# DLRM interaction and top MLP kernel: deeper gather ring and split lookahead, late table splitting by steps, rescheduled last two tiles, smaller DMA scratch

A Trainium2 kernel in raw Bass, reviewed for correctness before it was run.

## The reference

~~~python
import numpy as np
import jax
import jax.numpy as jnp
def _softmax(x, axis=-1):
    return jax.nn.softmax(x, axis=axis)
def _gelu(x):
    return jax.nn.gelu(x, approximate=True)
def _silu(x):
    return jax.nn.silu(x)
def _sigmoid(x):
    return jax.nn.sigmoid(x)
def _layernorm(x, axis=-1, eps=1e-05):
    m = jnp.mean(x, axis=axis, keepdims=True)
    v = jnp.var(x, axis=axis, keepdims=True)
    return (x - m) / jnp.sqrt(v + eps)
def _scatter_add(tgt, idx, src, axis=0):
    return tgt.at[idx].add(src)
def _segment_sum(src, seg, n):
    return jax.ops.segment_sum(src, seg, n)
kernel_name = 'mk_dlrm_tower_d1_rec_r8_b8615d'
def setup_inputs(seed: int=0):
    np.random.seed(seed)
    _w = jnp.asarray
    def _rec_inputs():
        import jax
        import jax.numpy as jnp
        _tk = jax.random.key(seed)
        ids = jnp.stack([jax.random.randint(jax.random.fold_in(_tk, 200 + f), (2048,), 0, v, jnp.int32) for f, v in enumerate([1250, 12500, 1250, 12500, 125000, 1250, 1000, 1250, 12500, 1250, 12500, 12500, 1250, 12500, 1000, 12500, 12500, 1000, 1250, 1250, 1000, 1000, 1250, 1250, 1250, 1250])], axis=1)
        tbl_0 = 0.05 * jax.random.normal(jax.random.fold_in(_tk, 500 + 0), (1250, 128), jnp.float32)
        tbl_1 = 0.05 * jax.random.normal(jax.random.fold_in(_tk, 500 + 1), (12500, 128), jnp.float32)
        tbl_2 = 0.05 * jax.random.normal(jax.random.fold_in(_tk, 500 + 2), (1250, 128), jnp.float32)
        tbl_3 = 0.05 * jax.random.normal(jax.random.fold_in(_tk, 500 + 3), (12500, 128), jnp.float32)
        tbl_4 = 0.05 * jax.random.normal(jax.random.fold_in(_tk, 500 + 4), (125000, 128), jnp.float32)
        tbl_5 = 0.05 * jax.random.normal(jax.random.fold_in(_tk, 500 + 5), (1250, 128), jnp.float32)
        tbl_6 = 0.05 * jax.random.normal(jax.random.fold_in(_tk, 500 + 6), (1000, 128), jnp.float32)
        tbl_7 = 0.05 * jax.random.normal(jax.random.fold_in(_tk, 500 + 7), (1250, 128), jnp.float32)
        tbl_8 = 0.05 * jax.random.normal(jax.random.fold_in(_tk, 500 + 8), (12500, 128), jnp.float32)
        tbl_9 = 0.05 * jax.random.normal(jax.random.fold_in(_tk, 500 + 9), (1250, 128), jnp.float32)
        tbl_10 = 0.05 * jax.random.normal(jax.random.fold_in(_tk, 500 + 10), (12500, 128), jnp.float32)
        tbl_11 = 0.05 * jax.random.normal(jax.random.fold_in(_tk, 500 + 11), (12500, 128), jnp.float32)
        tbl_12 = 0.05 * jax.random.normal(jax.random.fold_in(_tk, 500 + 12), (1250, 128), jnp.float32)
        tbl_13 = 0.05 * jax.random.normal(jax.random.fold_in(_tk, 500 + 13), (12500, 128), jnp.float32)
        tbl_14 = 0.05 * jax.random.normal(jax.random.fold_in(_tk, 500 + 14), (1000, 128), jnp.float32)
        tbl_15 = 0.05 * jax.random.normal(jax.random.fold_in(_tk, 500 + 15), (12500, 128), jnp.float32)
        tbl_16 = 0.05 * jax.random.normal(jax.random.fold_in(_tk, 500 + 16), (12500, 128), jnp.float32)
        tbl_17 = 0.05 * jax.random.normal(jax.random.fold_in(_tk, 500 + 17), (1000, 128), jnp.float32)
        tbl_18 = 0.05 * jax.random.normal(jax.random.fold_in(_tk, 500 + 18), (1250, 128), jnp.float32)
        tbl_19 = 0.05 * jax.random.normal(jax.random.fold_in(_tk, 500 + 19), (1250, 128), jnp.float32)
        tbl_20 = 0.05 * jax.random.normal(jax.random.fold_in(_tk, 500 + 20), (1000, 128), jnp.float32)
        tbl_21 = 0.05 * jax.random.normal(jax.random.fold_in(_tk, 500 + 21), (1000, 128), jnp.float32)
        tbl_22 = 0.05 * jax.random.normal(jax.random.fold_in(_tk, 500 + 22), (1250, 128), jnp.float32)
        tbl_23 = 0.05 * jax.random.normal(jax.random.fold_in(_tk, 500 + 23), (1250, 128), jnp.float32)
        tbl_24 = 0.05 * jax.random.normal(jax.random.fold_in(_tk, 500 + 24), (1250, 128), jnp.float32)
        tbl_25 = 0.05 * jax.random.normal(jax.random.fold_in(_tk, 500 + 25), (1250, 128), jnp.float32)
        _rk = jax.random.fold_in(_tk, 7)
        r_bottom_output = -0.000520686 + 1.00062 * jax.random.normal(jax.random.fold_in(_rk, 101), (2048, 128), jnp.float32)
        W_top1 = 0.0456912 * jax.random.normal(jax.random.fold_in(_tk, 801), (479, 512), jnp.float32)
        W_top2 = 0.0441942 * jax.random.normal(jax.random.fold_in(_tk, 802), (512, 256), jnp.float32)
        W_top3 = 0.0625 * jax.random.normal(jax.random.fold_in(_tk, 803), (256, 1), jnp.float32)
        b_top1 = jnp.zeros((512,), jnp.float32)
        b_top2 = jnp.zeros((256,), jnp.float32)
        return (r_bottom_output, ids, tbl_0, tbl_1, tbl_2, tbl_3, tbl_4, tbl_5, tbl_6, tbl_7, tbl_8, tbl_9, tbl_10, tbl_11, tbl_12, tbl_13, tbl_14, tbl_15, tbl_16, tbl_17, tbl_18, tbl_19, tbl_20, tbl_21, tbl_22, tbl_23, tbl_24, tbl_25, W_top1, b_top1, W_top2, b_top2, W_top3)
    r_bottom_output, ids, tbl_0, tbl_1, tbl_2, tbl_3, tbl_4, tbl_5, tbl_6, tbl_7, tbl_8, tbl_9, tbl_10, tbl_11, tbl_12, tbl_13, tbl_14, tbl_15, tbl_16, tbl_17, tbl_18, tbl_19, tbl_20, tbl_21, tbl_22, tbl_23, tbl_24, tbl_25, W_top1, b_top1, W_top2, b_top2, W_top3 = _rec_inputs()
    def _L0_rec_setup():
        import jax, jax.numpy as jnp
        import numpy as np
        NUM_FEATURES = 27
        _TRIU_I, _TRIU_J = np.triu_indices(NUM_FEATURES, k=1)
        key = jax.random.key(seed)
        k1, k2 = jax.random.split(key)
        bottom_output = jax.random.normal(k1, (2048, 128), dtype=jnp.float32)
        embeddings = jax.random.normal(k2, (2048, 26, 128), dtype=jnp.float32)
        return {'bottom_output': bottom_output, 'embeddings': embeddings}
    _L0_rec_all = _L0_rec_setup()
    _L0_rec_in = {k: v for k, v in _L0_rec_all.items() if k in ()}
    del _L0_rec_all
    return {'r_bottom_output': r_bottom_output, 'ids': ids, 'tbl_0': tbl_0, 'tbl_1': tbl_1, 'tbl_2': tbl_2, 'tbl_3': tbl_3, 'tbl_4': tbl_4, 'tbl_5': tbl_5, 'tbl_6': tbl_6, 'tbl_7': tbl_7, 'tbl_8': tbl_8, 'tbl_9': tbl_9, 'tbl_10': tbl_10, 'tbl_11': tbl_11, 'tbl_12': tbl_12, 'tbl_13': tbl_13, 'tbl_14': tbl_14, 'tbl_15': tbl_15, 'tbl_16': tbl_16, 'tbl_17': tbl_17, 'tbl_18': tbl_18, 'tbl_19': tbl_19, 'tbl_20': tbl_20, 'tbl_21': tbl_21, 'tbl_22': tbl_22, 'tbl_23': tbl_23, 'tbl_24': tbl_24, 'tbl_25': tbl_25, 'W_top1': W_top1, 'b_top1': b_top1, 'W_top2': W_top2, 'b_top2': b_top2, 'W_top3': W_top3}
def reference(r_bottom_output, ids, tbl_0, tbl_1, tbl_2, tbl_3, tbl_4, tbl_5, tbl_6, tbl_7, tbl_8, tbl_9, tbl_10, tbl_11, tbl_12, tbl_13, tbl_14, tbl_15, tbl_16, tbl_17, tbl_18, tbl_19, tbl_20, tbl_21, tbl_22, tbl_23, tbl_24, tbl_25, W_top1, b_top1, W_top2, b_top2, W_top3):
    import jax
    import jax.numpy as jnp
    def _L0_rec_ref(bottom_output, embeddings):
        import jax, jax.numpy as jnp
        import numpy as np
        NUM_FEATURES = 27
        _TRIU_I, _TRIU_J = np.triu_indices(NUM_FEATURES, k=1)
        all_emb = jnp.concatenate([bottom_output[:, None, :], embeddings], axis=1)
        gram = jnp.einsum('bfd,bgd->bfg', all_emb, all_emb)
        return gram[:, _TRIU_I, _TRIU_J]
    e = jnp.stack([tbl_0[ids[:, 0]], tbl_1[ids[:, 1]], tbl_2[ids[:, 2]], tbl_3[ids[:, 3]], tbl_4[ids[:, 4]], tbl_5[ids[:, 5]], tbl_6[ids[:, 6]], tbl_7[ids[:, 7]], tbl_8[ids[:, 8]], tbl_9[ids[:, 9]], tbl_10[ids[:, 10]], tbl_11[ids[:, 11]], tbl_12[ids[:, 12]], tbl_13[ids[:, 13]], tbl_14[ids[:, 14]], tbl_15[ids[:, 15]], tbl_16[ids[:, 16]], tbl_17[ids[:, 17]], tbl_18[ids[:, 18]], tbl_19[ids[:, 19]], tbl_20[ids[:, 20]], tbl_21[ids[:, 21]], tbl_22[ids[:, 22]], tbl_23[ids[:, 23]], tbl_24[ids[:, 24]], tbl_25[ids[:, 25]]], axis=1)
    z = _L0_rec_ref(r_bottom_output, e)
    z = z.reshape(z.shape[0], -1)
    h = jnp.concatenate([z, r_bottom_output], axis=1)
    h = jnp.maximum(h @ W_top1 + b_top1, 0.0)
    h = jnp.maximum(h @ W_top2 + b_top2, 0.0)
    y = h @ W_top3
    return y
_drawn_inputs = setup_inputs
def setup_inputs(seed=0):
    import zlib
    import numpy as np
    out = dict(_drawn_inputs(seed))
    spreads = {'b_top1': (0.0, 0.1), 'b_top2': (0.0, 0.1)}
    factors = {}
    for name, (base, spread) in spreads.items():
        noise = np.random.default_rng([zlib.crc32(name.encode()), seed]).standard_normal(out[name].shape)
        drawn = base * np.exp(spread * noise) if base else spread * noise
        out[name] = jnp.asarray(drawn.astype(out[name].dtype))
    for name, factor in factors.items():
        out[name] = (out[name] * factor).astype(out[name].dtype)
    return out
~~~

## The kernel before

This version passed the check below.

~~~python
import concourse.bass as bass
import numpy as np
from concourse import mybir
from contextlib import ExitStack
P = 128
BATCH = 2048
TILES = BATCH // P
D = 128
TABLES = 26
SLOTS = TABLES + 1
PAD = 32
NG = SLOTS - 1
HALF = SLOTS // 2
PAIRS = SLOTS * (SLOTS - 1) // 2
N1, N2 = 512, 256
C1 = N1 // P
PARTS = 2
ALWAYS = 16
SOMETIMES = 4
HOT = TABLES - ALWAYS
HOT_BASE = HOT - SOMETIMES
FOUR = 4
BLOCKS = P // PAD
TILE_COLUMNS = BLOCKS * (1 + ALWAYS // FOUR)
BOTTOM_SLOT = ALWAYS + SOMETIMES
ROWS = 128
RING = 3
TURNED = 2
EARLY = 4
XTILES = 4
WIDE = 2 * P
STAGES = 5
ONEHOTS = 5
BOTTOMS = 6
PIECE_MAX = 4
RUNS = 2
GROUPS_PER_BANK = 16
CHUNKS = [min(P, PAIRS - P * c) for c in range(-(-PAIRS // P))]
GROUPS = TILES // 2
HOTS = [HOT_BASE] + [HOT] * (GROUPS - 1)
FIRST = [sum(HOTS[:n]) for n in range(GROUPS + 1)]
LOOKUPS = [(n, u) for n in range(GROUPS) for u in range(HOTS[n])]
UNITS = []
for _t in range(TILES):
    if HOTS[_t // 2] == HOT_BASE:
        UNITS.append((_t, None))
    UNITS += [(_t, _j) for _j in range(BLOCKS)]
UNITS_OF = {b: [n for n, (t, j) in enumerate(UNITS) if BLOCKS * t + (j or 0) == b] for b in range(TILES * BLOCKS)}
JOBS = [(2 * m, 2 * m + 1) for m in range(GROUPS - 1)] + [(TILES - 2,), (TILES - 1,)]
JOB_OF = {t: (g, tiles.index(t)) for g, tiles in enumerate(JOBS) for t in tiles}
def hot_slot(u):
    return BOTTOM_SLOT + 1 + u if u < HOT_BASE else ALWAYS + u - HOT_BASE
def pieces(chunks):
    count = -(-chunks // PIECE_MAX)
    return [-(-chunks * h // count) for h in range(count + 1)]
def pick(rows):
    order = sorted(range(TABLES), key=lambda f: (rows[f], f))
    return order[:HOT], sorted(order[HOT:])
def features(hot, gathered):
    return [1 + f for f in gathered + hot[HOT_BASE:]] + [0] + [1 + f for f in hot[:HOT_BASE]]
def pair_row(a, b):
    f, g = min(a, b), max(a, b)
    return f * SLOTS - f * (f + 1) // 2 + g - f - 1
def folded_pairs():
    out = []
    for e in range(HALF, HALF + PAIRS):
        r, c = e // NG, e % NG
        if c >= HALF - r:
            out.append((HALF - r, c + 1))
        else:
            out.append((HALF + r, HALF + 1 + r + c))
    return out
def build(nc, table, rows_in, hot_ids, hot_tables, bottom_t, w1, b1, w2, row_vecs, out):
    fp32, fp32r, i16, i32 = mybir.dt.float32, mybir.dt.float32r, mybir.dt.int16, mybir.dt.int32
    ALU = mybir.AluOpType
    ACT = mybir.ActivationFunctionType
    HC = [t.shape[1] // D for t in hot_tables]
    HC_MAX = max(HC)
    PIECE = [pieces(c) for c in HC]
    FIRST_PIECE = [sum(len(p) - 1 for p in PIECE[:u]) for u in range(HOT + 1)]
    PIECE_OF = [(u, h) for u in range(HOT) for h in range(len(PIECE[u]) - 1)]
    ASKED = [(i, u, h) for i, (n, u) in enumerate(LOOKUPS) for h in range(len(PIECE[u]) - 1)]
    ASKED_AT = {(i, h): p for p, (i, u, h) in enumerate(ASKED)}
    PRODUCTS = [[PARTS * sum(HC[:u]) for u in range(h + 1)] for h in HOTS]
    SLICES = RUNS * BLOCKS * 2
    with ExitStack() as ctx:
        def sb(name, shape, dt=fp32):
            return ctx.enter_context(nc.sbuf_tensor(name, shape, dt))
        def ps(name, shape, dt=fp32):
            return ctx.enter_context(nc.psum_tensor(name, shape, dt))
        def sem(name):
            return ctx.enter_context(nc.semaphore(name))
        ident = sb("ident", [P, P])
        rows_sb = sb("rows_sb", [P, (TILES + 1) * TILE_COLUMNS], i32)
        idx = rows_sb[:, 0:TILES * TILE_COLUMNS]
        X = sb("X", [P, RING, BLOCKS, D])
        planes = sb("planes", [P, TURNED, BLOCKS, 2, D], i16)
        turned = sb("turned", [P, TURNED, 2 * BLOCKS, P], i16)
        XT = sb("XT", [P, XTILES, P, SLOTS])
        ids_wide = sb("ids_wide", [ROWS, HOT, WIDE], i16)
        row_number = sb("row_number", [P, HC_MAX], i16)
        row_value = sb("row_value", [P, HC_MAX])
        stage_sb = sb("stage_sb", [ROWS, STAGES * PIECE_MAX * D])
        stage = [stage_sb[:, PIECE_MAX * D * s:PIECE_MAX * D * (s + 1)] for s in range(STAGES)]
        tab = [sb(f"tab{u}", [ROWS, PARTS, HC[u] * D], fp32r) for u in range(HOT)]
        onehot = [sb(f"onehot{s}", [ROWS, PIECE_MAX, WIDE], fp32r) for s in range(ONEHOTS)]
        bottomT = sb("bottomT", [P, BOTTOMS, P])
        Z = sb("Z", [P, NG, PAD])
        folded = sb("folded", [P, HALF + 1, NG])
        fill_mask = sb("fill_mask", [P, HALF - 1, HALF - 1])
        w1_sb = sb("w1_sb", [P, len(CHUNKS) + 1, N1])
        w2_sb = sb("w2_sb", [P, C1, N2])
        b1_sb = sb("b1_sb", [P, C1])
        vec_sb = sb("vec_sb", [P, 2, N2])
        h1T = stage_sb[:, 0:C1 * 2 * P].rearrange("p (c s) -> p c s", c=C1)
        zt_at = [C1 * 2 * P + len(CHUNKS) * 2 * P * s for s in range(3)]
        ZT = [stage_sb[:, zt_at[s]:zt_at[s + 1]].rearrange("p (c t s) -> p c t s", t=2, s=P) for s in range(2)]
        h2 = sb("h2", [P, N2])
        y = sb("y", [P, TILES])
        xt_ps = ps("xt_ps", [P, 512])
        gram_ps = ps("gram_ps", [P, 2, 512])
        hot_ps = [ps(f"hot_ps{b}", [P, 512]) for b in range(2)]
        zt_ps = ps("zt_ps", [P, 512])
        h2_ps = ps("h2_ps", [P, 512])
        h1_ps = ps("h1_ps", [P, 512])
        rows_loaded = sem("rows_loaded")
        idx_ready = sem("idx_ready")
        gathered = [sem(f"gathered{g}") for g in range(RING)]
        ids_low_in = sem("ids_low_in")
        ids_high_in = sem("ids_high_in")
        stage_in = [sem(f"stage_in{s}") for s in range(STAGES)]
        bottom_in = [sem(f"bottom_in{s}") for s in range(BOTTOMS // 2)]
        w1_in = sem("w1_in")
        w2_in = sem("w2_in")
        b1_in = sem("b1_in")
        vecs_in = sem("vecs_in")
        ident_zero = sem("ident_zero")
        ident_ready = sem("ident_ready")
        mask_ones = sem("mask_ones")
        mask_ready = sem("mask_ready")
        rows_counted = sem("rows_counted")
        row_values = sem("row_values")
        pads_zero = sem("pads_zero")
        part0 = sem("part0")
        part1 = sem("part1")
        onehot_ready = sem("onehot_ready")
        piece_used = sem("piece_used")
        hot_full = sem("hot_full")
        hot_placed = sem("hot_placed")
        bottom_placed = sem("bottom_placed")
        planes_ready = sem("planes_ready")
        turned_in = [sem(f"turned_in{s}") for s in range(TURNED)]
        xt_moved = sem("xt_moved")
        gram_full = sem("gram_full")
        z_ready = sem("z_ready")
        folded_high = sem("folded_high")
        folded_all = sem("folded_all")
        zt_full = sem("zt_full")
        zt_moved = sem("zt_moved")
        h1_full = sem("h1_full")
        h1_moved = sem("h1_moved")
        h2_full = sem("h2_full")
        h2_moved = sem("h2_moved")
        prod_done = sem("prod_done")
        y_out = sem("y_out")
        block = ctx.enter_context(nc.Block())
        def wait(eng, s, value):
            if value > 0:
                eng.wait_ge(s, value)
        def h1_bank(g, c):
            if g < len(JOBS) - 1:
                return h1_ps[:, 2 * P * (c % 2):2 * P * (c % 2) + P * len(JOBS[g])]
            return (h1_ps, xt_ps, hot_ps[0], hot_ps[1])[c][:, 0:P]
        def slice_of(b, begin=0, end=RUNS):
            n = b // (2 * BLOCKS) + 1
            if n == GROUPS:
                return n, 0, 0
            at = RUNS * (b % (2 * BLOCKS))
            return n, PRODUCTS[n][-1] * (at + begin) // SLICES, PRODUCTS[n][-1] * (at + end) // SLICES
        def ended(b):
            n, low, high = slice_of(b)
            return [FIRST[n] + u for u in range(HOTS[n % GROUPS]) if low < PRODUCTS[n % GROUPS][u + 1] <= high]
        def pieces_ended(b):
            n, low, high = slice_of(b)
            return [ASKED_AT[FIRST[n] + u, h] for u in range(HOTS[n % GROUPS]) for h in range(len(PIECE[u]) - 1)
                    if low < PRODUCTS[n % GROUPS][u] + PARTS * PIECE[u][h + 1] <= high]
        def is_last(p):
            i, u, h = ASKED[p]
            return h == len(PIECE[u]) - 2
        def wait_bottom(eng, t):
            eng.wait_ge(bottom_in[t // 2 % 3], 16 * (t // BOTTOMS + 1))
        @block.sync
        def _(sp):
            LOW = HOT // 2
            def turn(n):
                sp.wait_ge(planes_ready, n + 1)
                wait(sp, xt_moved, n - TURNED + 1)
                sp.dma_start_transpose(turned[:, n % TURNED, :, :], planes[:, n % TURNED, :, :, :].rearrange("p k h d -> p (k h d)")
                                       ).then_inc(turned_in[n % TURNED], 16)
            def load_low_ids(n):
                if n > 0:
                    sp.wait_ge(onehot_ready, ASKED_AT[FIRST[n - 1] + LOW, 0])
                sp.dma_start(ids_wide[:, 0:LOW, :], hot_ids[n:n + 1, 0:LOW, :].to_broadcast([ROWS, LOW, WIDE])
                             ).then_inc(ids_low_in, 16)
            def load_high_ids(n):
                wait(sp, onehot_ready, ASKED_AT[FIRST[n], 0])
                sp.dma_start(ids_wide[:, LOW:HOTS[n], :],
                             hot_ids[n:n + 1, LOW:HOTS[n], :].to_broadcast([ROWS, HOTS[n] - LOW, WIDE])
                             ).then_inc(ids_high_in, 16)
            def load_piece(q):
                u, h = PIECE_OF[q]
                begin, end = PIECE[u][h], PIECE[u][h + 1]
                wait(sp, part1, q - STAGES + 1)
                sp.dma_start(stage[q % STAGES][:, 0:D * (end - begin)], hot_tables[u][:, D * begin:D * end]
                             ).then_inc(stage_in[q % STAGES], 16)
            def load_bottom(k):
                slot = k % (BOTTOMS // 2)
                if k >= BOTTOMS // 2:
                    sp.wait_ge(h1_full, C1 * (k - BOTTOMS // 2 + 1))
                    sp.wait_ge(bottom_placed, 2 * (k - BOTTOMS // 2 + 1))
                sp.dma_start(bottomT[:, 2 * slot:2 * slot + 2, :], bottom_t[:, 2 * k:2 * k + 2, :]
                             ).then_inc(bottom_in[slot], 16)
            sp.dma_start(rows_sb[:], rows_in).then_inc(rows_loaded, 16)
            load_piece(0)
            load_low_ids(0)
            for q in range(1, STAGES):
                load_piece(q)
            load_high_ids(0)
            for q in range(STAGES, FIRST_PIECE[HOT_BASE]):
                load_piece(q)
            sp.dma_start(b1_sb[:], b1).then_inc(b1_in, 16)
            load_bottom(0)
            load_low_ids(1)
            turn(0)
            turn(1)
            load_high_ids(1)
            for q in range(FIRST_PIECE[HOT_BASE], FIRST_PIECE[HOT_BASE + 1]):
                load_piece(q)
            for b in range(1, EARLY):
                for n in UNITS_OF[b]:
                    turn(n)
                for q in range(FIRST_PIECE[HOT_BASE + b], FIRST_PIECE[HOT_BASE + b + 1]):
                    load_piece(q)
            load_bottom(1)
            load_bottom(2)
            sp.dma_start(w1_sb[:], w1).then_inc(w1_in, 16)
            sp.dma_start(w2_sb[:], w2).then_inc(w2_in, 16)
            sp.dma_start(vec_sb[:], row_vecs.to_broadcast([P, 2, N2])).then_inc(vecs_in, 16)
            for b in range(EARLY, TILES * BLOCKS):
                for n in UNITS_OF[b]:
                    turn(n)
                n = b // (2 * BLOCKS)
                if b % (2 * BLOCKS) == 0 and 2 <= n + 1 < GROUPS:
                    load_low_ids(n + 1)
                if b % (2 * BLOCKS) == 2 and 2 <= n + 1 < GROUPS:
                    load_high_ids(n + 1)
                if b % (2 * BLOCKS) == 3 and BOTTOMS // 2 <= n + 1 < GROUPS:
                    load_bottom(n + 1)
            sp.wait_ge(prod_done, TILES)
            sp.dma_start(out, y[:]).then_inc(y_out, 16)
            sp.wait_ge(y_out, 16)
        @block.gpsimd
        def _(pool):
            pool.memset(ident[:], 0.0).then_inc(ident_zero, 1)
            pool.wait_ge(ident_zero, 1)
            pool.affine_select(out=ident[:], in_=ident[:], compare_op=ALU.not_equal, fill=1.0, base=0,
                               pattern=[[-1, P]], channel_multiplier=1).then_inc(ident_ready, 1)
            pool.iota(row_number[:], pattern=[[ROWS, HC_MAX]], base=0, channel_multiplier=1
                      ).then_inc(rows_counted, 1)
            pool.memset(fill_mask[:], 1.0).then_inc(mask_ones, 1)
            pool.wait_ge(mask_ones, 1)
            pool.affine_select(out=fill_mask[:], in_=fill_mask[:], compare_op=ALU.is_ge, fill=0.0,
                               base=HALF - 2, pattern=[[-1, HALF - 1], [-1, HALF - 1]], channel_multiplier=0
                               ).then_inc(mask_ready, 1)
            pool.wait_ge(idx_ready, 1)
            for n, (t, j) in enumerate(UNITS):
                wait(pool, planes_ready, n - RING + 1)
                for k in range(FOUR):
                    column = TILE_COLUMNS * t + (k if j is None else BLOCKS + FOUR * j + k)
                    pool.indirect_dma_start(X[:, n % RING, k, :], None, table,
                                            bass.IndirectOffsetOnAxis(idx[:, column:column + 1], 0)
                                            ).then_inc(gathered[n % RING], 16)
        @block.tensor
        def _(pe):
            def gram(b, run):
                t, j = b // BLOCKS, b % BLOCKS
                if run == 0:
                    pe.wait_ge(xt_moved, UNITS_OF[b][-1] + 1)
                    if j == 0:
                        pe.wait_ge(hot_placed, FIRST[t // 2 + 1])
                        pe.wait_ge(bottom_placed, t + 1)
                        wait(pe, z_ready, t)
                count = PAD // RUNS
                for pos in range(PAD * j + count * run, PAD * j + count * (run + 1)):
                    group, q = pos // 4, pos % 4
                    at = NG * (group % GROUPS_PER_BANK)
                    sample = XT[:, t % XTILES, pos, :]
                    mm = pe.matmul(gram_ps[PAD * q:PAD * q + SLOTS, group // GROUPS_PER_BANK, at:at + NG],
                                   sample, sample[:, 1:SLOTS], start=True, stop=True)
                if run == RUNS - 1:
                    mm.then_inc(gram_full, 1)
            def lookups(n, begin, end):
                for at in range(begin, end):
                    u = sum(1 for p in PRODUCTS[n][1:] if p <= at)
                    i = FIRST[n] + u
                    c, part = (at - PRODUCTS[n][u]) // PARTS, (at - PRODUCTS[n][u]) % PARTS
                    if at == PRODUCTS[n][u]:
                        wait(pe, hot_placed, i - 1)
                    h = sum(1 for begin in PIECE[u][1:] if begin <= c)
                    p = ASKED_AT[i, h]
                    if part == 0 and c == PIECE[u][h]:
                        if n < 2:
                            pe.wait_ge(part0, FIRST_PIECE[u] + h + 1)
                            pe.wait_ge(part1, FIRST_PIECE[u] + h + 1)
                        pe.wait_ge(onehot_ready, p + 1)
                    mm = pe.matmul(hot_ps[i % 2][:, 0:WIDE], tab[u][:, part, D * c:D * (c + 1)],
                                   onehot[p % ONEHOTS][:, c - PIECE[u][h], :],
                                   start=(c == 0 and part == 0), stop=(c == HC[u] - 1 and part == PARTS - 1))
                    if at + 1 == PRODUCTS[n][u + 1]:
                        mm.then_inc(hot_full, 1)
                    elif part == PARTS - 1 and c + 1 == PIECE[u][h + 1]:
                        mm.then_inc(piece_used, 1)
            def lookup_run(b, run):
                n, low, high = slice_of(b, run, run + 1)
                lookups(n, low, high)
            def z_transposes(t):
                pe.wait_ge(folded_all, t + 1)
                wait(pe, zt_moved, t)
                pairs = folded[:].rearrange("p r c -> p (r c)")[:, HALF:HALF + PAIRS]
                for c, k in enumerate(CHUNKS):
                    mm = pe.transpose(zt_ps[0:k, P * c:P * (c + 1)], pairs[:, P * c:P * c + k], ident[:])
                mm.then_inc(zt_full, 1)
            def layer1(g, c):
                tiles = JOBS[g]
                count = len(tiles)
                if c == 0:
                    if g == 0:
                        pe.wait_ge(w1_in, 16)
                    pe.wait_ge(zt_moved, tiles[-1] + 1)
                    wait_bottom(pe, tiles[0])
                if g == len(JOBS) - 1:
                    pe.wait_ge(h1_moved, C1 * g)
                    pe.wait_ge(xt_moved, len(UNITS))
                    pe.wait_ge(hot_placed, len(LOOKUPS))
                elif c % 2 == 0:
                    wait(pe, h1_moved, C1 * g + c)
                bottom = tiles[0] % BOTTOMS
                pe.matmul(h1_bank(g, c), w1_sb[:, len(CHUNKS), P * c:P * (c + 1)],
                          bottomT[:, bottom:bottom + count, :], start=True, stop=False)
                for j, k in enumerate(CHUNKS):
                    mm = pe.matmul(h1_bank(g, c), w1_sb[0:k, j, P * c:P * (c + 1)],
                                   ZT[g % 2][0:k, j, 0:count, :], start=False, stop=(j == len(CHUNKS) - 1))
                mm.then_inc(h1_full, 1)
            def layer2(t):
                g = JOB_OF[t][0]
                if t == 0:
                    pe.wait_ge(w2_in, 16)
                wait(pe, h2_moved, t)
                for c in range(C1):
                    pe.wait_ge(h1_moved, C1 * g + c + 1)
                    mm = pe.matmul(h2_ps[:, 0:N2], h1T[:, c, P * (t % 2):P * (t % 2 + 1)], w2_sb[:, c, :],
                                   start=(c == 0), stop=(c == C1 - 1))
                mm.then_inc(h2_full, 1)
            def mlp(t, j):
                g = t // 2 - 1
                if j == 1 and t > 0:
                    z_transposes(t - 1)
                if t == TILES - 1 and j >= 2:
                    layer1(len(JOBS) - 2, 2 * (j - 2))
                    layer1(len(JOBS) - 2, 2 * (j - 2) + 1)
                if g >= 0:
                    if t % 2 == 0 and j >= 2:
                        layer1(g, j - 2)
                    if t % 2 == 1 and j < 2:
                        layer1(g, j + 2)
                    if t % 2 == 1 and j >= 2:
                        layer2(2 * g + j - 2)
            def step(b):
                lookup_run(b, 0)
                gram(b, 0)
                for run in range(1, RUNS):
                    lookup_run(b, run)
                    gram(b, run)
                mlp(b // BLOCKS, b % BLOCKS)
            pe.wait_ge(ident_ready, 1)
            pe.wait_ge(pads_zero, 2)
            for u in range(HOT_BASE):
                lookups(0, PRODUCTS[0][u], PRODUCTS[0][u + 1])
            for b in range(TILES * BLOCKS):
                step(b)
            z_transposes(TILES - 1)
            layer2(TILES - 2)
            for c in range(C1):
                layer1(len(JOBS) - 1, c)
            layer2(TILES - 1)
        def move_xt(eng, copy, n):
            t, j = UNITS[n]
            words = XT[:].bitcast(i16).rearrange("d t s (f h) -> d t s f h", h=2)
            eng.wait_ge(turned_in[n % TURNED], 16 * (n // TURNED + 1))
            if j is None:
                wait(eng, gram_full, BLOCKS * (t - XTILES + 1))
                for h in range(2):
                    moved = copy(words[:, t % XTILES, :, ALWAYS:ALWAYS + SOMETIMES, h].rearrange("d (k s) f -> d k s f", k=FOUR),
                                 turned[:, n % TURNED, h::2, :].rearrange("d k (s f) -> d k s f", f=FOUR))
            else:
                wait(eng, gram_full, BLOCKS * (t - XTILES) + j + 1)
                for h in range(2):
                    moved = copy(words[:, t % XTILES, PAD * j:PAD * (j + 1), 0:ALWAYS, h].rearrange("d s (k f) -> d s k f", f=FOUR),
                                 turned[:, n % TURNED, h::2, :].rearrange("d k (s f) -> d s k f", f=FOUR))
            moved.then_inc(xt_moved, 1)
        @block.vector
        def _(dve):
            def one_hot(p):
                if p >= len(ASKED):
                    return
                i, u, h = ASKED[p]
                n = LOOKUPS[i][0]
                if u == 0 and h == 0:
                    dve.wait_ge(ids_low_in, 16 * (n + 1))
                if u == HOT // 2 and h == 0:
                    dve.wait_ge(ids_high_in, 16 * (n + 1))
                before = p - ONEHOTS
                if before >= 0 and is_last(before):
                    dve.wait_ge(hot_full, ASKED[before][0] + 1)
                elif before >= 0:
                    dve.wait_ge(piece_used, sum(1 for k in range(before + 1) if not is_last(k)))
                for c in range(PIECE[u][h], PIECE[u][h + 1]):
                    compared = dve.tensor_scalar(onehot[p % ONEHOTS][:, c - PIECE[u][h], :], ids_wide[:, u, :],
                                                 row_value[:, c:c + 1], None, ALU.is_equal)
                compared.then_inc(onehot_ready, 1)
            def z_transpose(t):
                dve.wait_ge(gram_full, BLOCKS * (t + 1))
                wait(dve, folded_all, t)
                dve.transpose(Z[:].rearrange("p g (b m) -> p g b m", b=2),
                              gram_ps[:, :, 0:NG * GROUPS_PER_BANK].rearrange("p b (m g) -> p g b m", g=NG)
                              ).then_inc(z_ready, 1)
            def fold(t):
                dve.wait_ge(z_ready, t + 1)
                wait(dve, zt_full, t)
                dve.tensor_copy(folded[:], Z[:, :, HALF::-1].rearrange("p g f -> p f g")).then_inc(folded_high, 1)
                dve.wait_ge(folded_high, t + 1)
                first = PAD * (HALF - 1) + HALF + 1 + PAD + 1
                low = Z[:].rearrange("p g f -> p (g f)")[:, first:first + (PAD + 1) * (HALF - 1)]
                dve.copy_predicated(folded[:, 1:HALF, 0:HALF - 1], fill_mask[:].bitcast(i32),
                                    low.rearrange("p (r c) -> p r c", c=PAD + 1)[:, :, 0:HALF - 1]
                                    ).then_inc(folded_all, 1)
            def move_zt(t):
                g, at = JOB_OF[t]
                dve.wait_ge(zt_full, t + 1)
                wait(dve, h1_full, C1 * (g - 1))
                dve.tensor_copy(ZT[g % 2][:, :, at, :],
                                zt_ps[:, 0:len(CHUNKS) * P].rearrange("p (c s) -> p c s", s=P)).then_inc(zt_moved, 1)
            def layer3(t):
                if t == 0:
                    dve.wait_ge(vecs_in, 16)
                dve.wait_ge(h2_full, t + 1)
                wait(dve, prod_done, t)
                dve.tensor_tensor(h2[:], h2_ps[:, 0:N2], vec_sb[:, 0, :], ALU.add).then_inc(h2_moved, 1)
                dve.wait_ge(h2_moved, t + 1)
                dve.scalar_tensor_tensor(h2[:], h2[:], 0.0, vec_sb[:, 1, :], ALU.max, ALU.mult,
                                         accum_out=y[:, t:t + 1]).then_inc(prod_done, 1)
            def split_second(q):
                u, h = PIECE_OF[q]
                at = slice(D * PIECE[u][h], D * PIECE[u][h + 1])
                dve.wait_ge(part0, q + 1)
                dve.tensor_tensor(tab[u][:, 1, at], stage[q % STAGES][:, 0:at.stop - at.start], tab[u][:, 0, at],
                                  ALU.subtract).then_inc(part1, 1)
            def step(b):
                t, j = b // BLOCKS, b % BLOCKS
                if j == 0 and t > 0:
                    z_transpose(t - 1)
                if j == 2 and t > 0:
                    move_zt(t - 1)
                for p in pieces_ended(b):
                    one_hot(p + ONEHOTS)
                if j == 0 and t > 0:
                    fold(t - 1)
                if b < SOMETIMES:
                    u = HOT_BASE + b
                    for q in range(FIRST_PIECE[u], FIRST_PIECE[u + 1]):
                        split_second(q)
                if t >= 3 and t % 2 == 1 and j == 3:
                    layer3(t - 3)
                if t >= 4 and t % 2 == 0 and j == 0:
                    layer3(t - 3)
            dve.wait_ge(rows_loaded, 16)
            chunks = idx.rearrange("p (t c) -> p t c", t=TILES)
            starts = rows_sb[:, TILES * TILE_COLUMNS:].rearrange("p (t c) -> p t c", t=1)
            dve.tensor_tensor(chunks, chunks, starts.to_broadcast([P, TILES, TILE_COLUMNS]), ALU.add
                              ).then_inc(idx_ready, 1)
            dve.memset(gram_ps[:], 0.0).then_inc(pads_zero, 1)
            dve.memset(zt_ps[:], 0.0).then_inc(pads_zero, 1)
            dve.wait_ge(rows_counted, 1)
            dve.tensor_copy(row_value[:], row_number[:]).then_inc(row_values, 1)
            dve.wait_ge(row_values, 1)
            for q in range(FIRST_PIECE[HOT_BASE]):
                split_second(q)
                one_hot(q)
            dve.wait_ge(mask_ready, 1)
            for p in range(FIRST_PIECE[HOT_BASE], FIRST_PIECE[HOT_BASE] + ONEHOTS):
                one_hot(p)
            for b in range(TILES * BLOCKS):
                step(b)
            z_transpose(TILES - 1)
            fold(TILES - 1)
            layer3(TILES - 3)
            move_zt(TILES - 1)
            layer3(TILES - 2)
            layer3(TILES - 1)
        @block.scalar
        def _(act):
            def moves(b):
                for n in UNITS_OF.get(b, []):
                    move_xt(act, nc.scalar.copy, n)
            def split_words(b):
                for n in UNITS_OF.get(b, []):
                    act.wait_ge(gathered[n % RING], 16 * FOUR * (n // RING + 1))
                    if n >= TURNED:
                        act.wait_ge(turned_in[n % TURNED], 16 * (n // TURNED))
                    act.copy(planes[:, n % TURNED, :, :, :],
                             X[:, n % RING, :, :].bitcast(i16).rearrange("p k (d h) -> p k h d", h=2)
                             ).then_inc(planes_ready, 1)
            def place_hot(i):
                n, u = LOOKUPS[i]
                at = 2 * n % XTILES
                act.wait_ge(hot_full, i + 1)
                wait(act, gram_full, 2 * BLOCKS * (n - 1))
                act.copy(XT[:, at:at + 2, :, hot_slot(u)], hot_ps[i % 2][:, 0:WIDE].rearrange("d (t s) -> d t s", t=2)
                         ).then_inc(hot_placed, 1)
            def place_bottom(t):
                if t == TILES:
                    return
                wait(act, gram_full, BLOCKS * (t - XTILES + 1))
                wait_bottom(act, t)
                act.copy(XT[:, t % XTILES, :, BOTTOM_SLOT].rearrange("d (g q) -> d g q", q=4),
                         bottomT[:, t % BOTTOMS, :].rearrange("d (q g) -> d g q", q=4)).then_inc(bottom_placed, 1)
            def relu(g, c):
                tiles = JOBS[g]
                act.wait_ge(h1_full, C1 * g + (c + 1 if g == len(JOBS) - 1 else c - c % 2 + 2))
                if c == 0:
                    wait(act, h2_full, tiles[0] if len(tiles) == 2 else tiles[0] - 1)
                if g == 0 and c == 0:
                    act.wait_ge(part1, FIRST_PIECE[HOT])
                at = P * (tiles[0] % 2)
                act.activation(h1T[:, c, at:at + P * len(tiles)], h1_bank(g, c), ACT.Relu,
                               bias=b1_sb[:, c:c + 1]).then_inc(h1_moved, 1)
            def split_first(q):
                u, h = PIECE_OF[q]
                at = slice(D * PIECE[u][h], D * PIECE[u][h + 1])
                act.wait_ge(stage_in[q % STAGES], 16 * (q // STAGES + 1))
                act.copy(tab[u][:, 0, at], stage[q % STAGES][:, 0:at.stop - at.start]).then_inc(part0, 1)
            def relus(t, j):
                g = t // 2 - 1
                if g >= 0 and t % 2 == 1 and j == 0:
                    relu(g, 0)
                    relu(g, 1)
                if g >= 0 and t % 2 == 1 and j == 2:
                    relu(g, 2)
                    relu(g, 3)
            def step(b):
                t, j = b // BLOCKS, b % BLOCKS
                relus(t, j)
                moves(b + 1)
                for i in ended(b):
                    place_hot(i)
                if j == 2:
                    place_bottom(t + 1)
                split_words(b + 2)
                if b < SOMETIMES:
                    u = HOT_BASE + b
                    for q in range(FIRST_PIECE[u], FIRST_PIECE[u + 1]):
                        split_first(q)
                if t == TILES - 1 and j >= 2:
                    relu(len(JOBS) - 2, 2 * (j - 2))
                    relu(len(JOBS) - 2, 2 * (j - 2) + 1)
            for u in range(HOT_BASE):
                for q in range(FIRST_PIECE[u], FIRST_PIECE[u + 1]):
                    split_first(q)
                if u > 0:
                    place_hot(u - 1)
                if u == HOT_BASE - 2:
                    split_words(0)
            place_hot(HOT_BASE - 1)
            moves(0)
            split_words(1)
            act.wait_ge(b1_in, 16)
            place_bottom(0)
            for b in range(TILES * BLOCKS):
                step(b)
            for c in range(C1):
                relu(len(JOBS) - 1, c)
def kernel(**inputs):
    import numpy as _np
    import concourse.bacc as _bacc
    from concourse import mybir as _mybir
    from concourse.bass_utils import run_bass_kernel_spmd as _run
    tables = [_np.asarray(inputs[f"tbl_{f}"]) for f in range(TABLES)]
    hot, rest = pick([t.shape[0] for t in tables])
    ids = _np.asarray(inputs["ids"])
    pos = _np.arange(P)
    lane = PAD * (pos % 4) + pos // 4
    sample = lane[None, :] * TILES + _np.arange(TILES)[:, None]
    listed = rest + hot[HOT_BASE:]
    starts = _np.cumsum([0] + [tables[f].shape[0] for f in listed])[:-1].astype(_np.int32)
    wanted = ids[sample][:, :, listed].reshape(TILES, BLOCKS, PAD, TILE_COLUMNS // BLOCKS, FOUR)
    always = wanted[:, :, :, :-1].transpose(2, 4, 0, 1, 3).reshape(P, TILES, ALWAYS)
    extra = wanted[:, :, :, -1].transpose(2, 3, 0, 1).reshape(P, TILES, BLOCKS)
    columns = _np.concatenate([extra, always], axis=2).reshape(P, TILES * TILE_COLUMNS)
    lists = starts.reshape(TILE_COLUMNS // BLOCKS, FOUR).T
    lists = _np.concatenate([_np.repeat(lists[:, -1:], BLOCKS, axis=1), _np.tile(lists[:, :-1], (1, BLOCKS))], axis=1)
    starts = _np.tile(lists, (PAD, 1))
    hot_ids = ids[sample][:, :, hot].reshape(GROUPS, WIDE, HOT).transpose(0, 2, 1).astype(_np.int16)
    feature = features(hot, rest)
    pairs = [pair_row(feature[a], feature[b]) for a, b in folded_pairs()]
    order = pairs + [0] * (P * len(CHUNKS) - PAIRS) + [PAIRS + d for d in range(D)]
    w1 = _np.asarray(inputs["W_top1"])[order].reshape(len(CHUNKS) + 1, P, N1).transpose(1, 0, 2)
    host = {
        "table": _np.concatenate([tables[f] for f in listed], axis=0),
        "rows": _np.concatenate([columns, starts], axis=1),
        "hot_ids": hot_ids,
        "bottom_t": _np.asarray(inputs["r_bottom_output"]).reshape(P, TILES, D).transpose(2, 1, 0),
        "w1": w1,
        "b1": _np.asarray(inputs["b_top1"]).reshape(C1, P).T,
        "w2": _np.asarray(inputs["W_top2"]).reshape(C1, P, N2).transpose(1, 0, 2),
        "vecs": _np.stack([_np.asarray(inputs["b_top2"]), _np.asarray(inputs["W_top3"])[:, 0]])[None],
    }
    for u, f in enumerate(hot):
        padded = _np.pad(tables[f], ((0, -tables[f].shape[0] % ROWS), (0, 0)))
        host[f"hot{u}"] = padded.reshape(-1, ROWS, D).transpose(1, 0, 2).reshape(ROWS, -1)
    nc = _bacc.Bacc("TRN2", target_bir_lowering=False, num_devices=1, dynamic_dma_scratch_size=4096)
    arrays, dram = {}, {}
    for name, a in host.items():
        a = _np.ascontiguousarray(a)
        arrays[f"in_{name}_dram"] = a
        dram[name] = nc.dram_tensor(f"in_{name}_dram", a.shape, _mybir.dt.from_np(a.dtype), kind="ExternalInput").ap()
    out = nc.dram_tensor("out_0_dram", (P, TILES), _mybir.dt.float32, kind="ExternalOutput").ap()
    build(nc, dram["table"], dram["rows"], dram["hot_ids"], [dram[f"hot{u}"] for u in range(HOT)],
          dram["bottom_t"], dram["w1"], dram["b1"], dram["w2"], dram["vecs"], out)
    r = _run(nc, [arrays], core_ids=[0])
    return _np.asarray(r.results[0]["out_0_dram"]).reshape(BATCH, 1)
~~~

## The change

The change gives the row gathers one more X slot and lets ScalarE split gathered rows three blocks ahead rather than two, so the transposes are fed earlier. The extra SBUF comes from halving the dynamic DMA scratch. The late hot-table pieces are split at a fixed number per step, ahead of the gathered rows. The last two tiles get their own TensorE, ScalarE and VectorE order, so that layers 1 to 3 of earlier tiles fill the waits before the final tile.

~~~diff
--- before.py
+++ after.py
@@ -23,22 +23,26 @@
 BLOCKS = P // PAD
 TILE_COLUMNS = BLOCKS * (1 + ALWAYS // FOUR)
 BOTTOM_SLOT = ALWAYS + SOMETIMES
 ROWS = 128
-RING = 3
+RING = 4
 TURNED = 2
+AHEAD = 3
 EARLY = 4
 XTILES = 4
 WIDE = 2 * P
 STAGES = 5
 ONEHOTS = 5
 BOTTOMS = 6
 PIECE_MAX = 4
 RUNS = 2
+SPLIT_STEPS = 4
 GROUPS_PER_BANK = 16
 CHUNKS = [min(P, PAIRS - P * c) for c in range(-(-PAIRS // P))]
 GROUPS = TILES // 2
+LAST = 2 * BLOCKS * (GROUPS - 1)
 HOTS = [HOT_BASE] + [HOT] * (GROUPS - 1)
+LATE = HOTS.index(HOT)
 FIRST = [sum(HOTS[:n]) for n in range(GROUPS + 1)]
 LOOKUPS = [(n, u) for n in range(GROUPS) for u in range(HOTS[n])]
 UNITS = []
 for _t in range(TILES):
@@ -80,8 +84,10 @@
     FIRST_PIECE = [sum(len(p) - 1 for p in PIECE[:u]) for u in range(HOT + 1)]
     PIECE_OF = [(u, h) for u in range(HOT) for h in range(len(PIECE[u]) - 1)]
     ASKED = [(i, u, h) for i, (n, u) in enumerate(LOOKUPS) for h in range(len(PIECE[u]) - 1)]
     ASKED_AT = {(i, h): p for p, (i, u, h) in enumerate(ASKED)}
+    LATE_PIECES = list(range(FIRST_PIECE[HOT_BASE], FIRST_PIECE[HOT]))
+    PER_STEP = -(-len(LATE_PIECES) // SPLIT_STEPS)
     PRODUCTS = [[PARTS * sum(HC[:u]) for u in range(h + 1)] for h in HOTS]
     SLICES = RUNS * BLOCKS * 2
     with ExitStack() as ctx:
         def sb(name, shape, dt=fp32):
@@ -308,9 +314,9 @@
                         wait(pe, hot_placed, i - 1)
                     h = sum(1 for begin in PIECE[u][1:] if begin <= c)
                     p = ASKED_AT[i, h]
                     if part == 0 and c == PIECE[u][h]:
-                        if n < 2:
+                        if n <= LATE:
                             pe.wait_ge(part0, FIRST_PIECE[u] + h + 1)
                             pe.wait_ge(part1, FIRST_PIECE[u] + h + 1)
                         pe.wait_ge(onehot_ready, p + 1)
                     mm = pe.matmul(hot_ps[i % 2][:, 0:WIDE], tab[u][:, part, D * c:D * (c + 1)],
@@ -364,11 +370,8 @@
             def mlp(t, j):
                 g = t // 2 - 1
                 if j == 1 and t > 0:
                     z_transposes(t - 1)
-                if t == TILES - 1 and j >= 2:
-                    layer1(len(JOBS) - 2, 2 * (j - 2))
-                    layer1(len(JOBS) - 2, 2 * (j - 2) + 1)
                 if g >= 0:
                     if t % 2 == 0 and j >= 2:
                         layer1(g, j - 2)
                     if t % 2 == 1 and j < 2:
@@ -381,16 +384,43 @@
                 for run in range(1, RUNS):
                     lookup_run(b, run)
                     gram(b, run)
                 mlp(b // BLOCKS, b % BLOCKS)
+            def last_step(b):
+                j = b % BLOCKS
+                if b < TILES * BLOCKS - BLOCKS:
+                    gram_block(b)
+                    mlp(b // BLOCKS, j)
+                if b == TILES * BLOCKS - BLOCKS:
+                    gram_block(b)
+                    layer1(len(JOBS) - 3, 2)
+                    layer1(len(JOBS) - 3, 3)
+                if b == TILES * BLOCKS - BLOCKS + 1:
+                    gram_block(b)
+                    z_transposes(TILES - 2)
+                    layer2(TILES - 4)
+                if b == TILES * BLOCKS - BLOCKS + 2:
+                    gram_block(b)
+                    layer1(len(JOBS) - 2, 0)
+                    layer1(len(JOBS) - 2, 1)
+                    layer1(len(JOBS) - 2, 2)
+                    layer1(len(JOBS) - 2, 3)
+                    layer2(TILES - 3)
+                if b == TILES * BLOCKS - 1:
+                    layer2(TILES - 2)
+                    gram_block(b)
+            def gram_block(b):
+                for run in range(RUNS):
+                    gram(b, run)
             pe.wait_ge(ident_ready, 1)
             pe.wait_ge(pads_zero, 2)
             for u in range(HOT_BASE):
                 lookups(0, PRODUCTS[0][u], PRODUCTS[0][u + 1])
-            for b in range(TILES * BLOCKS):
+            for b in range(LAST):
                 step(b)
+            for b in range(LAST, TILES * BLOCKS):
+                last_step(b)
             z_transposes(TILES - 1)
-            layer2(TILES - 2)
             for c in range(C1):
                 layer1(len(JOBS) - 1, c)
             layer2(TILES - 1)
         def move_xt(eng, copy, n):
@@ -446,8 +476,10 @@
                                     ).then_inc(folded_all, 1)
             def move_zt(t):
                 g, at = JOB_OF[t]
                 dve.wait_ge(zt_full, t + 1)
+                if t == 0:
+                    dve.wait_ge(part1, FIRST_PIECE[HOT])
                 wait(dve, h1_full, C1 * (g - 1))
                 dve.tensor_copy(ZT[g % 2][:, :, at, :],
                                 zt_ps[:, 0:len(CHUNKS) * P].rearrange("p (c s) -> p c s", s=P)).then_inc(zt_moved, 1)
             def layer3(t):
@@ -470,18 +502,21 @@
                 if j == 0 and t > 0:
                     z_transpose(t - 1)
                 if j == 2 and t > 0:
                     move_zt(t - 1)
-                for p in pieces_ended(b):
+                freed = pieces_ended(b)
+                for p in freed[:1]:
+                    one_hot(p + ONEHOTS)
+                if t >= 3 and t % 2 == 1 and j == 3 and t < TILES - 1:
+                    layer3(t - 3)
+                if t == TILES - 1 and j >= 2:
+                    layer3(t - 5 + j)
+                for p in freed[1:]:
                     one_hot(p + ONEHOTS)
                 if j == 0 and t > 0:
                     fold(t - 1)
-                if b < SOMETIMES:
-                    u = HOT_BASE + b
-                    for q in range(FIRST_PIECE[u], FIRST_PIECE[u + 1]):
-                        split_second(q)
-                if t >= 3 and t % 2 == 1 and j == 3:
-                    layer3(t - 3)
+                for q in LATE_PIECES[PER_STEP * b:PER_STEP * (b + 1)]:
+                    split_second(q)
                 if t >= 4 and t % 2 == 0 and j == 0:
                     layer3(t - 3)
             dve.wait_ge(rows_loaded, 16)
             chunks = idx.rearrange("p (t c) -> p t c", t=TILES)
@@ -500,13 +535,12 @@
             for p in range(FIRST_PIECE[HOT_BASE], FIRST_PIECE[HOT_BASE] + ONEHOTS):
                 one_hot(p)
             for b in range(TILES * BLOCKS):
                 step(b)
+            layer3(TILES - 2)
             z_transpose(TILES - 1)
             fold(TILES - 1)
-            layer3(TILES - 3)
             move_zt(TILES - 1)
-            layer3(TILES - 2)
             layer3(TILES - 1)
         @block.scalar
         def _(act):
             def moves(b):
@@ -553,27 +587,31 @@
                 g = t // 2 - 1
                 if g >= 0 and t % 2 == 1 and j == 0:
                     relu(g, 0)
                     relu(g, 1)
-                if g >= 0 and t % 2 == 1 and j == 2:
+                if g >= 0 and t % 2 == 1 and j == (1 if t == TILES - 1 else 2):
                     relu(g, 2)
                     relu(g, 3)
             def step(b):
                 t, j = b // BLOCKS, b % BLOCKS
                 relus(t, j)
+                if b == TILES * BLOCKS - 2:
+                    relu(len(JOBS) - 2, 0)
+                    relu(len(JOBS) - 2, 1)
                 moves(b + 1)
+                if b == TILES * BLOCKS - 2:
+                    relu(len(JOBS) - 2, 2)
+                    relu(len(JOBS) - 2, 3)
                 for i in ended(b):
                     place_hot(i)
                 if j == 2:
                     place_bottom(t + 1)
-                split_words(b + 2)
-                if b < SOMETIMES:
-                    u = HOT_BASE + b
-                    for q in range(FIRST_PIECE[u], FIRST_PIECE[u + 1]):
-                        split_first(q)
-                if t == TILES - 1 and j >= 2:
-                    relu(len(JOBS) - 2, 2 * (j - 2))
-                    relu(len(JOBS) - 2, 2 * (j - 2) + 1)
+                for q in LATE_PIECES[PER_STEP * b:PER_STEP * (b + 1)]:
+                    split_first(q)
+                if b < TILES * BLOCKS - 1 - AHEAD:
+                    split_words(b + AHEAD)
+                if b == TILES * BLOCKS - 3:
+                    split_words(b + 2)
             for u in range(HOT_BASE):
                 for q in range(FIRST_PIECE[u], FIRST_PIECE[u + 1]):
                     split_first(q)
                 if u > 0:
@@ -581,9 +619,10 @@
                 if u == HOT_BASE - 2:
                     split_words(0)
             place_hot(HOT_BASE - 1)
             moves(0)
-            split_words(1)
+            for b in range(1, AHEAD):
+                split_words(b)
             act.wait_ge(b1_in, 16)
             place_bottom(0)
             for b in range(TILES * BLOCKS):
                 step(b)
@@ -626,9 +665,9 @@
     }
     for u, f in enumerate(hot):
         padded = _np.pad(tables[f], ((0, -tables[f].shape[0] % ROWS), (0, 0)))
         host[f"hot{u}"] = padded.reshape(-1, ROWS, D).transpose(1, 0, 2).reshape(ROWS, -1)
-    nc = _bacc.Bacc("TRN2", target_bir_lowering=False, num_devices=1, dynamic_dma_scratch_size=4096)
+    nc = _bacc.Bacc("TRN2", target_bir_lowering=False, num_devices=1, dynamic_dma_scratch_size=2048)
     arrays, dram = {}, {}
     for name, a in host.items():
         a = _np.ascontiguousarray(a)
         arrays[f"in_{name}_dram"] = a
~~~

## The check

The check is the build for the chip, then a run in the instruction-level simulator with its race detector on. The run must end, and the outputs must be finite and agree with the reference within bounds. The ways it can end:

A. it passes
B. a data race: two accesses to the same memory (SBUF, PSUM or DRAM) that nothing orders, a PSUM bank conflict among them
C. a semaphore race: a wait that different increments can meet, or an increment or clear that is not ordered with a wait and can change what the wait sees
D. deadlock or hang: instructions wait on each other for ever, whether the build finds the cycle, the simulator stops, or the run times out
E. NaN or inf turns up in an output or on the way
F. wrong values: finite, but they differ from the reference by more than the check allows
G. a read of memory that was never written or still holds another tile's data, or an access out of bounds
H. the build refuses the kernel: no space, an operand or instruction that the hardware rules do not allow, or a check of the builder such as low-precision accumulation
I. the chip stops the program with an error

## The review, before the run

**Constants.** The hot tables have 8 chunks (five tables) and 10 chunks (five tables), so `FIRST_PIECE[6]` = 13 and `FIRST_PIECE[10]` = 25. `LATE_PIECES` is 13..24 and `PER_STEP` = 3, so steps 0–3 take the same three pieces as before and later slices are empty. `LATE` = 1, so `n <= LATE` equals the old `n < 2`. There are 66 units; from block 5 on, block b is unit b+2.

**SBUF.** The tensors sum to about 225,484 bytes per partition. With 2,048 of scratch that is 227,532 of 229,376. X grew by 2,048 and the scratch shrank by the same amount, so it fits as before.

**X ring.** A gather waits for `planes_ready >= n-3`, so unit n-4 has been read. Each `gathered[n % 4]` takes four DMAs of 16 and is awaited at multiples of 64. No later gather on that semaphore can start before that wait. Safe.

**planes and turned.** The split of unit n waits for the transpose of n-2. `turn(n)` waits for `xt_moved >= n-1`. At step b ScalarE moves unit b+3 and then splits b+5, which needs the transpose of b+3, already awaited. Every block is split once: 0–2 in the prologue, 3–62 at b = 0..59, and 63 at b = 61.

**Start-up cycle, the likeliest deadlock.**
- At ACT step 1, `split_words(4)` covers units 5 and 6, and unit 6 needs `turn(4)`.
- SP issues `turn(4)` only after `load_piece(21)`, which needs `part1 >= 17`, that is `split_second(16)`.
- That needs `split_first(16)`, which now precedes `split_words` in the same step. The one-hots ahead of it need only PE step 1, whose `hot_placed >= 7` and `xt_moved >= 3` are already met.
- At step 2, unit 7 needs `turn(5)`, behind `load_piece(24)` with `part1 >= 20`. `split_first(19)` is issued first, so this closes too.
- At DVE step 6 the next group's low ids sit behind `turn(10)`. That needs ACT step 5 only.

**Tail, PE against ACT and DVE.**
- b=60: `layer1(6,2)` needs `h1_moved >= 26`, from the relus at ACT step 60.
- b=61: `z_transposes(14)` needs `fold(14)` from DVE step 60. `layer2(12)` needs `h1_moved` 28, from the relus now at j==1.
- b=62: `layer1(7,0)` needs `zt_moved >= 15` from DVE step 62, whose `move_zt` precedes `layer3(12)`. `layer1(7,2)` needs 30, from the two relus before `moves(63)`. `layer2(13)` needs `h2_moved` 13, from `layer3(12)`.
- b=63: `layer2(14)` needs `h1_moved` 32 from ACT step 62 and `h2_moved` 14 from `layer3(13)`. The following gram needs `xt_moved` 66, already given.
- After the loop, `layer3(14)` precedes `z_transpose(15)`, and its matmul precedes gram 63. No cycle.

layer3 runs 0..15 in order, and layer2 likewise.

**Reuse in the tail.** `relu(7,0)` waits for `h2_full >= 13` before overwriting tile 12's half of h1T; job 8 waits for 14. `move_zt(14)` waits for `h1_full >= 24` and `move_zt(15)` for 28, which covers the last readers of each ZT half. The stage_sb aliases are guarded by `part1 >= 25`, now in `move_zt` as well; all 25 are posted by step 3.

**PSUM.** For jobs 0 to 7 the c=0 relu reads h1_ps only after c=1 is complete. PE rewrites the bank only after both relus. Job 8's other banks wait for `hot_placed` 76 and `xt_moved` 66. gram, z, zt and h2 keep their guards.

**Numerics and shapes.** Arithmetic, layouts and host packing are untouched.

**Least trust.** `dynamic_dma_scratch_size=2048`, with up to 16 gathers outstanding instead of 12. If each engine's ring has 2,048/16 = 128 descriptors and a 128-row gather uses about nine per engine, 16 gathers want 144. One gather fits easily, and completed gathers should free space without kernel action. A builder or simulator size rule here cannot be seen from the code.

A 82%, B 4%, C 2%, D 5%, E 0.5%, F 1.5%, G 1%, H 3%, I 1%

Forecast: A

## The result

The version passed the check.

## An earlier try

An earlier version of this change deadlocked:

~~~text
DeadlockException: Deadlock detected!
simulate(): machine quiescent with 17 timeline(s) still parked — deadlock:
  core 0 I-109: parked on SemWait { wait: SyncWait { sync_type: semaphore, id: 128, ant_name: Some("part1"), wait_mode: sem_ge_imm, wait_value: Some(17), wait_reg: None }, receive_overhead_ns: 0 }
  core 0 I-1541: parked on SemWait { wait: SyncWait { sync_type: semaphore, id: 132, ant_name: Some("hot_placed"), wait_mode: sem_ge_imm, wait_value: Some(9), wait_reg: None }, receive_overhead_ns: 12 }
  core 0 I-489: parked on SemWait { wait: SyncWait { sync_type: semaphore, id: 134, ant_name: Some("planes_ready"), wait_mode: sem_ge_imm, wait_value: Some(7), wait_reg: None }, receive_overhead_ns: 8 }
  core 0 I-5643: parked on SemWait { wait: SyncWait { sync_type: semaphore, id: 127, ant_name: Some("part0"), wait_mode: sem_ge_imm, wait_value: Some(17), wait_reg: None }, receive_overhead_ns: 7 }
  core 0 I-5645: parked on DeviceAcquire { device: Engine { engine: DVE, component: WAIT_STAGE }, role: OTHER, parts: DeviceParts { mask: 65535, mode: 0 } }
[cut]
~~~

From that version to this one:

~~~diff
--- before.py
+++ after.py
@@ -605,12 +605,12 @@
                     place_hot(i)
                 if j == 2:
                     place_bottom(t + 1)
+                for q in LATE_PIECES[PER_STEP * b:PER_STEP * (b + 1)]:
+                    split_first(q)
                 if b < TILES * BLOCKS - 1 - AHEAD:
                     split_words(b + AHEAD)
                 if b == TILES * BLOCKS - 3:
                     split_words(b + 2)
-                for q in LATE_PIECES[PER_STEP * b:PER_STEP * (b + 1)]:
-                    split_first(q)
             for u in range(HOT_BASE):
                 for q in range(FIRST_PIECE[u], FIRST_PIECE[u + 1]):
                     split_first(q)
~~~

## Which parts matter

Each of these was run through the same check:

- the change without its part at lines 450 to 483 (from `wait(dve, h1_full, C1 * (g - 1))`) of the kernel before: deadlocked ("DeadlockException: Deadlock detected! / simulate(): machine quiescent with 5 timeline(s) still parked — deadlock: /   core 0 I-347: parked on SemWait { wait: SyncWait { sync_type: semaphore, id: 148, ant_name: Some("prod_done"), wait_mode: sem_ge_imm, wait_value: Some(16), wait_reg: None }, receive_overhead_ns: 0 }")

## Why

Two shown runs bear on the start-up and the tail. The rest follows from reading the code.

**Start-up.** Ten-chunk tables make three pieces and eight-chunk tables two, so the late pieces are 13..24, three per step.
- On SP the early loop runs `turn(3)`, then `load_piece` for 19, 20 and 21, then `turn(4)`. `load_piece(21)` first runs `wait(sp, part1, q - STAGES + 1)`, which is `part1` at 17.
- On DVE `part1` 17 comes from `split_second(16)`, which waits `part0` at 17.
- On ScalarE `part0` 17 comes from `split_first(16)`, in step 1. That step also runs `split_words(4)`, units 5 and 6. Unit 6 waits `turned_in[0]` at 48: the transposes of units 0, 2 and 4.

The earlier try ran `split_words` before `split_first`. ScalarE then waited for `turn(4)`, which sits behind SP's wait on `part1`. That depends on DVE, which depends on a `split_first` placed later on ScalarE.

The printed parks fit: `part1` 17, `part0` 17, `planes_ready` 7 (Pool at unit 10), and `hot_placed` 9 (TensorE in step 2, while ScalarE has placed only eight). ScalarE's own park is in the cut part, so its place is inferred by counting. The only difference between that try and this version is the order of the `split_first` loop and the `split_words` calls.

The longer lookahead made the order matter. In the kernel before, `split_words(4)` ran at step 2, after `split_first(16)` of step 1. Step 2 now has the same shape: unit 7 needs `turn(5)`, behind `load_piece(24)` and `part1` 20, and `split_first(19)` now comes first.

**Tail.** TensorE runs `layer2(13)` at b=62, then at b=63 `layer2(14)` ahead of `gram_block(b)`. `layer2(14)` needs `h2_moved` 14, from `layer3(13)`. DVE gives it at t=15, j=3 through `layer3(t - 5 + j)`. After the loop it runs `layer3(TILES - 2)` before `z_transpose(TILES - 1)`.

The run without the part at lines 450 to 483 restores the old DVE step and leaves the new ending. `layer3(12)` then runs at j=3, the next call is `layer3(14)`, and `layer3(13)` is never issued. By count TensorE holds at `layer2(14)` and DVE at `layer3(14)`. The one printed park is SP at `prod_done` 16. The other four are not printed.

Keeping `layer3(13)` after `z_transpose(15)` would also lock: the transpose needs gram 63, which TensorE runs after `layer2(14)` (not run).

**Reuse in the tail.** `relu(7, c)` writes only the first half of `h1T`, after `h2_full` 13, so `layer2(13)` can still read the second half. `move_zt(14)` waits `h1_full` 24 and `move_zt(15)` waits 28, the last readers of each `ZT` half.

**X ring and split count.** Pool waits `planes_ready` at n-3 before refilling a slot, so unit n-4 has been read. Blocks 3..62 are split at steps 0..59, and block 63 at step 61 through `split_words(b + 2)`. Losing that line would leave the last transpose without planes (not run).

**Space.** The tensors sum to 225,484 bytes per partition. With 2,048 of scratch they fit in 229,376; with 4,096 they would exceed it by 204, if scratch is charged per partition (not run).

**Not settled.** The left-out run removed the new `part1` wait in `move_zt` together with the step reordering, so it does not show whether that wait is needed. The kernel before passed without it. The `freed[:1]` split, `RING = 4` and the scratch size were not tested singly.

## On a chip

The pass leaves open whether 2,048 bytes of scratch hold the descriptors of up to 16 outstanding gathers. The Trainium skill's page "Debugging Trainium Hangs" names too many descriptors for the SBUF carveout on the Pool queue as a cause of hangs. No chip run is shown.

## The review in hindsight

The forecast was right, and the deciding step was the start-up trace. The review followed `split_words(4)` to unit 6, to `turn(4)`, to `load_piece(21)` and `part1 >= 17`, and closed the loop with "That needs `split_first(16)`, which now precedes `split_words` in the same step." That is the cycle the earlier try fell into, found from the code alone, with an order that breaks it.

The tail trace also stated the dependency the left-out run broke: `layer2(14)` needs "`h2_moved` 14 from `layer3(13)`", and it checked that "layer3 runs 0..15 in order".

"Least trust" went to the scratch size, on a ring model introduced with "If"; that point cannot be settled from the code, and no chip run settles it. The shares put deadlock first among the failures, at 5%. The shown failures of near versions were both deadlocks, one from order and one from a missing call, in places the review had already closed.

## What to carry to other kernels

When a lookahead grows by one, recount at start-up which transfer the earlier-moved work waits for, and what the issuing queue must pass before it gets there. If that queue waits, directly or through another engine, on work that the lookahead's own engine issues later, the order locks, as the earlier try showed. Swapping the two parts of the step was the mend here; a new order needs the same recount. When a tail is rescheduled by hand, list every call of each stage on each engine: one missing `layer3` call was enough to stop the run.
